# A change to a kernel

A Trainium2 kernel in Tile for eight cores. Each change is traced through the code before it is run; then its result is given, and at the end why.

## The inputs

From the reference program:

~~~python
kernel_name = 'mk_xattn_seq_d1_seqx_r8_237627'
_drawn_inputs = setup_float32
def setup_float32(seed: int=0):
    np.random.seed(seed)
    _w = jnp.asarray
    def _rec_inputs():
        import jax
        import jax.numpy as jnp
        _rk = jax.random.key(0)
        x = -0.0002928 + 1 * jax.random.normal(jax.random.fold_in(_rk, 1), (64, 64, 256), jnp.float32)
        _lenS = 64 - jax.random.randint(jax.random.fold_in(_rk, 7), (64,), 0, max(1, 64 // 4) + 1, jnp.int32)
        _lenS2 = 64 - jax.random.randint(jax.random.fold_in(_rk, 8), (64,), 0, max(1, 64 // 4) + 1, jnp.int32)
        _ctx_2048P = jax.random.normal(jax.random.fold_in(_rk, 11), (64, 16, 256), jnp.float32)
        _ctx_2048c = jax.random.dirichlet(jax.random.fold_in(_rk, 511), 0.3 * jnp.ones((16,), jnp.float32), (64, 64))
        _ctx_2048t = jnp.einsum('bsk,bkd->bsd', _ctx_2048c, _ctx_2048P)
        _ctx_2048t = _ctx_2048t * jax.lax.rsqrt(jnp.mean(jnp.square(_ctx_2048t)) + 1e-12) * 0.953939
        ctx_2048 = -1.39393e-06 + 0.999914 * (_ctx_2048t + 0.3 * jax.random.normal(jax.random.fold_in(_rk, 611), (64, 64, 256), jnp.float32))
        return (x, ctx_2048)
    x, ctx_2048 = _rec_inputs()
    def _L0_xattn_setup():
        import jax, jax.numpy as jnp
        import numpy as np
        N, C, S, S2, H, CTX = (4, 64, 256, 256, 8, 64)
        EPS = 1e-05
        key = jax.random.key(0)
        ks = jax.random.split(key, 6)
        sd = lambda fan: 1.0 / np.sqrt(fan)
        return {'input': jax.random.normal(ks[0], (N, C, S), jnp.float32), 'context': jax.random.normal(ks[1], (N, CTX, S2), jnp.float32), 'gamma': jnp.ones((C,), jnp.float32), 'beta': jnp.zeros((C,), jnp.float32), 'Wq': jax.random.normal(ks[2], (C * H, C), jnp.float32) * sd(C), 'bq': jnp.zeros((C * H,), jnp.float32), 'Wkv': jax.random.normal(ks[3], (C * H * 2, CTX), jnp.float32) * sd(CTX), 'bkv': jnp.zeros((C * H * 2,), jnp.float32), 'Wo': jax.random.normal(ks[4], (C, C * H), jnp.float32) * sd(C * H), 'bo': jnp.zeros((C,), jnp.float32)}
    _L0_xattn_all = _L0_xattn_setup()
    _L0_xattn_in = {k: v for k, v in _L0_xattn_all.items() if k in ('gamma', 'beta', 'Wq', 'bq', 'Wkv', 'bkv', 'Wo', 'bo')}
    del _L0_xattn_all
    return {'x': x, 'ctx_2048': ctx_2048, 'L0_xattn_gamma': _L0_xattn_in['gamma'], 'L0_xattn_beta': _L0_xattn_in['beta'], 'L0_xattn_Wq': _L0_xattn_in['Wq'], 'L0_xattn_bq': _L0_xattn_in['bq'], 'L0_xattn_Wkv': _L0_xattn_in['Wkv'], 'L0_xattn_bkv': _L0_xattn_in['bkv'], 'L0_xattn_Wo': _L0_xattn_in['Wo'], 'L0_xattn_bo': _L0_xattn_in['bo']}
def setup_float32(seed=0):
    import zlib
    import numpy as np
    out = dict(_drawn_inputs(seed))
    spreads = {'L0_xattn_gamma': (1.0, 0.2),
     'L0_xattn_beta': (0.0, 0.1),
     'L0_xattn_bq': (0.0, 0.1),
     'L0_xattn_bkv': (0.0, 0.1),
     'L0_xattn_bo': (0.0, 0.1)}
    factors = {}
    for name, (base, spread) in spreads.items():
        noise = np.random.default_rng([zlib.crc32(name.encode()), seed]).standard_normal(out[name].shape)
        drawn = base * np.exp(spread * noise) if base else spread * noise
        out[name] = jnp.asarray(drawn.astype(out[name].dtype))
    for name, factor in factors.items():
        out[name] = (out[name] * factor).astype(out[name].dtype)
    return out
def setup_inputs():
    return {k: jnp.asarray(v).astype(jnp.bfloat16) for k, v in setup_float32(0).items()}
~~~

## The kernel

This version passes the check below.

~~~python
from concourse import bass, mybir
BF16 = mybir.dt.bfloat16
F32 = mybir.dt.float32
ALU = mybir.AluOpType
ACTF = mybir.ActivationFunctionType
AX = mybir.AxisListType
CORES = ("core_a", "core_b", "hbm")
def input_shard_spec():
    return {"x": (CORES, None, None), "ctx_2048": (CORES, None, None)}
def kernel(tc, ins, outs):
    nc = tc.nc
    x, ctx = ins["x"], ins["ctx_2048"]
    gamma, beta = ins["L0_xattn_gamma"], ins["L0_xattn_beta"]
    wq, bq = ins["L0_xattn_Wq"], ins["L0_xattn_bq"]
    wkv, bkv = ins["L0_xattn_Wkv"], ins["L0_xattn_bkv"]
    wo, bo = ins["L0_xattn_Wo"], ins["L0_xattn_bo"]
    out = outs[0]
    from contextlib import ExitStack
    with ExitStack() as es:
        const = es.enter_context(tc.sbuf_pool(name="const", bufs=1))
        work = es.enter_context(tc.sbuf_pool(name="work", bufs=3))
        ps_s = es.enter_context(tc.psum_pool(name="ps_s", bufs=2))
        ps_z = es.enter_context(tc.psum_pool(name="ps_z", bufs=2))
        ps_t = es.enter_context(tc.psum_pool(name="ps_t", bufs=1))
        ps_f = es.enter_context(tc.psum_pool(name="ps_f", bufs=1))
        x_sb = const.tile([128, 4, 256], BF16, name="x_sb")
        for j in range(4):
            nc.sync.dma_start(out=x_sb[:, j, :], in_=x[2 * j : 2 * j + 2].rearrange("t c s -> (t c) s"))
        wq_sb = const.tile([128, 4, 64], BF16, name="wq_sb")
        nc.scalar.dma_start(out=wq_sb[:], in_=wq[:, :].rearrange("(h p) c -> p h c", p=128))
        wkv_sb = const.tile([128, 8, 64], BF16, name="wkv_sb")
        nc.scalar.dma_start(out=wkv_sb[:], in_=wkv[:, :].rearrange("(h p) c -> p h c", p=128))
        wo_sb = const.tile([64, 512], BF16, name="wo_sb")
        nc.scalar.dma_start(out=wo_sb[:], in_=wo[:, :])
        ctxd = const.tile([128, 8, 256], BF16, name="ctxd")
        for dup in range(2):
            nc.sync.dma_start(out=ctxd[64 * dup : 64 * dup + 64], in_=ctx[:, :, :].rearrange("b d s -> d b s"))
        bq_sb = const.tile([128, 4], BF16, name="bq_sb")
        bv_sb = const.tile([128, 4], BF16, name="bv_sb")
        gb_sb = const.tile([128, 3], BF16, name="gb_sb")
        nc.gpsimd.dma_start(out=bq_sb[:], in_=bq[:].rearrange("(h p) -> p h", p=128))
        for dup in range(2):
            r = slice(64 * dup, 64 * dup + 64)
            nc.gpsimd.dma_start(out=gb_sb[r, 0:1], in_=gamma[:].rearrange("(c o) -> c o", o=1))
            nc.gpsimd.dma_start(out=gb_sb[r, 1:2], in_=beta[:].rearrange("(c o) -> c o", o=1))
        nc.gpsimd.dma_start(out=bv_sb[:], in_=bkv[512:1024].rearrange("(h p) -> p h", p=128))
        for dup in range(2):
            r = slice(64 * dup, 64 * dup + 64)
            nc.gpsimd.dma_start(out=gb_sb[r, 2:3], in_=bo[:].rearrange("(c o) -> c o", o=1))
        ident = const.tile([128, 128], BF16, name="ident")
        nc.gpsimd.memset(ident[:], 1.0)
        nc.gpsimd.affine_select(
            out=ident[:], in_=ident[:], pattern=[[-1, 128]], compare_op=ALU.is_equal,
            fill=0.0, base=0, channel_multiplier=1,
        )
        blk = const.tile([128, 2, 64], F32, name="blk")
        nc.vector.memset(blk[:], 0.0)
        nc.vector.memset(blk[0:64, 0, :], 1.0 / 64)
        nc.vector.memset(blk[64:128, 1, :], 1.0 / 64)
        st = const.tile([128, 4, 2], F32, name="st")
        for j in range(4):
            bs = work.tile([128, 6], F32, name="bs")
            nc.vector.bn_stats(out=bs[:], in_=x_sb[:, j, :])
            nc.vector.bn_aggr(out=st[:, j, :], in_=bs[:])
        sq = const.tile([128, 4], F32, name="sq")
        nc.vector.tensor_tensor(out=sq[:], in0=st[:, :, 0], in1=st[:, :, 0], op=ALU.mult)
        nc.vector.tensor_tensor(out=st[:, :, 1], in0=st[:, :, 1], in1=sq[:], op=ALU.add)
        st_ps = ps_t.tile([128, 4, 2], F32, name="t_ps")
        nc.tensor.matmul(st_ps[:], lhsT=blk[:].rearrange("p a b -> p (a b)"), rhs=st[:].rearrange("p a b -> p (a b)"), start=True, stop=True)
        mu = const.tile([128, 4, 2], F32, name="mu")
        nc.vector.tensor_copy(out=mu[:], in_=st_ps[:])
        rs = const.tile([128, 4], F32, name="rs")
        sc = const.tile([128, 4], F32, name="sc")
        sh = const.tile([128, 4], F32, name="sh")
        gbf = const.tile([128, 3], F32, name="gbf")
        nc.vector.tensor_copy(out=gbf[:], in_=gb_sb[:])
        nc.vector.tensor_tensor(out=rs[:], in0=mu[:, :, 0], in1=mu[:, :, 0], op=ALU.mult)
        nc.vector.tensor_tensor(out=rs[:], in0=mu[:, :, 1], in1=rs[:], op=ALU.subtract)
        nc.vector.tensor_scalar(out=rs[:], in0=rs[:], scalar1=0.0, scalar2=1e-5, op0=ALU.max, op1=ALU.add)
        nc.scalar.activation(out=rs[:], in_=rs[:], func=ACTF.Sqrt)
        nc.vector.reciprocal(out=rs[:], in_=rs[:])
        nc.vector.tensor_scalar(out=sc[:], in0=rs[:], scalar1=gbf[:, 0:1], scalar2=None, op0=ALU.mult)
        nc.vector.tensor_tensor(out=sh[:], in0=mu[:, :, 0], in1=sc[:], op=ALU.mult)
        nc.vector.tensor_scalar(out=sh[:], in0=sh[:], scalar1=-1.0, scalar2=gbf[:, 1:2], op0=ALU.mult, op1=ALU.add)
        xn = const.tile([128, 4, 256], BF16, name="xn")
        for j in range(4):
            nc.vector.tensor_scalar(out=xn[:, j, :], in0=x_sb[:, j, :], scalar1=sc[:, j : j + 1], scalar2=sh[:, j : j + 1], op0=ALU.mult, op1=ALU.add)
        wq2 = const.tile([128, 4, 2, 64], BF16, name="wq2")
        for dup in range(2):
            nc.gpsimd.tensor_copy(out=wq2[:, :, dup, :], in_=wq_sb[:])
        a_ps = ps_s.tile([128, 2, 512], F32, name="s_ps")
        for hp in range(4):
            for par in range(2):
                r = slice(64 * par, 64 * par + 64)
                nc.tensor.matmul(
                    a_ps[:, par, 64 * hp : 64 * hp + 64],
                    lhsT=wq2[r, hp].rearrange("p a b -> p (a b)"), rhs=wkv_sb[r, hp, :], start=True, stop=True,
                )
        a_sb = const.tile([128, 4, 2, 64], BF16, name="a_sb")
        for par in range(2):
            nc.scalar.copy(out=a_sb[:, :, par, :], in_=a_ps[:, par, 0:256].rearrange("p (h d) -> p h d", h=4))
        u_ps = ps_f.tile([128, 4], F32, name="f_ps")
        for hp in range(4):
            for par in range(2):
                r = slice(64 * par, 64 * par + 64)
                nc.tensor.matmul(u_ps[r, hp : hp + 1], lhsT=wkv_sb[r, hp, :], rhs=bq_sb[r, hp : hp + 1], start=True, stop=True)
        u_sb = const.tile([128, 4], F32, name="u_sb")
        nc.vector.tensor_copy(out=u_sb[:], in_=u_ps[:])
        ctxT = const.tile([128, 8, 2, 65], BF16, name="ctxT")
        nc.gpsimd.memset(ctxT[:], 1.0)
        for g in range(2):
            c_ps = ps_z.tile([128, 8, 64], BF16, name="z_ps")
            for i in range(8):
                b, kt = 4 * g + i // 2, i % 2
                nc.tensor.transpose(c_ps[:, i, :], ctxd[0:64, b, 128 * kt : 128 * kt + 128], ident[0:64, 0:64])
            nc.vector.tensor_copy(out=ctxT[:, 4 * g : 4 * g + 4, :, 0:64], in_=c_ps[:].rearrange("p (b k) d -> p b k d", k=2))
        w_ps = ps_t.tile([128, 4, 64], BF16, name="t_ps")
        for hp in range(4):
            nc.tensor.transpose(w_ps[:, hp, :], wo_sb[:, 128 * hp : 128 * hp + 128], ident[0:64, 0:64])
        woT = const.tile([128, 4, 2, 64], BF16, name="woT")
        for dup in range(2):
            nc.vector.tensor_copy(out=woT[:, :, dup, :], in_=w_ps[:])
        b_ps = ps_f.tile([128, 4, 64], F32, name="f_ps")
        for hp in range(4):
            for par in range(2):
                r = slice(64 * par, 64 * par + 64)
                nc.tensor.matmul(b_ps[r, hp, :], lhsT=wkv_sb[r, 4 + hp, :], rhs=woT[r, hp, 0, :], start=True, stop=True)
        bt_sb = const.tile([128, 4, 64], BF16, name="bt_sb")
        nc.vector.tensor_copy(out=bt_sb[:], in_=b_ps[:])
        o_ps = ps_t.tile([128, 1], F32, name="t_ps")
        for hp in range(4):
            nc.tensor.matmul(o_ps[:], lhsT=woT[:, hp].rearrange("p a b -> p (a b)"), rhs=bv_sb[:, hp : hp + 1], start=hp == 0, stop=hp == 3)
        ob = const.tile([128, 1], F32, name="ob")
        nc.vector.tensor_tensor(out=ob[:], in0=o_ps[:], in1=gbf[:, 2:3], op=ALU.add)
        res = const.tile([128, 4, 256], BF16, name="res")
        every = [const.tile([128, 8, 256], BF16, name=f"every{j}") for j in range(4)]
        def project(j):
            g_sb = work.tile([128, 2, 4, 256], BF16, name="g_sb")
            for hq in range(2):
                g_ps = ps_s.tile([128, 2, 512], F32, name="s_ps")
                for hi in range(2):
                    for t in range(2):
                        r = slice(64 * t, 64 * t + 64)
                        nc.tensor.matmul(
                            g_ps[:, t, 256 * hi : 256 * hi + 256],
                            lhsT=a_sb[r, 2 * hq + hi].rearrange("p a b -> p (a b)"), rhs=xn[r, j, :], start=True, stop=True,
                        )
                for hi in range(2):
                    hp = 2 * hq + hi
                    nc.vector.tensor_scalar(
                        out=g_sb[:, :, hp, :], in0=g_ps[:, :, 256 * hi : 256 * hi + 256],
                        scalar1=u_sb[:, hp : hp + 1], scalar2=None, op0=ALU.add,
                    )
            return g_sb
        def attend(j, g_sb):
            zts = []
            for t in range(2):
                b = 2 * j + t
                zt = work.tile([128, 4, 256], BF16, name="zt", bufs=4)
                zts.append(zt)
                for hq in range(2):
                    ps = []
                    for kt in range(2):
                        s_ps = ps_s.tile([128, 2, 512], F32, name="s_ps")
                        for par in range(2):
                            r = slice(64 * par, 64 * par + 64)
                            nc.tensor.matmul(
                                s_ps[:, par, :], lhsT=ctxd[r, b, 128 * kt : 128 * kt + 128],
                                rhs=g_sb[r, t, 2 * hq : 2 * hq + 2, :].rearrange("p h q -> p (h q)"), start=True, stop=True,
                            )
                        p = work.tile([128, 2, 2, 256], BF16, name="p", bufs=6)
                        nc.scalar.activation(out=p[:].rearrange("p a h q -> p (a h q)"), in_=s_ps[:].rearrange("p a c -> p (a c)"), func=ACTF.Exp, scale=0.125)
                        ps.append(p)
                    t_ps = ps_t.tile([128, 2, 256], BF16, name="t_ps")
                    for qt in range(2):
                        z_ps = ps_z.tile([128, 4, 65], F32, name="z_ps")
                        for hi in range(2):
                            for par in range(2):
                                for kt in range(2):
                                    nc.tensor.matmul(
                                        z_ps[:, 2 * hi + par, :], lhsT=ps[kt][:, par, hi, 128 * qt : 128 * qt + 128],
                                        rhs=ctxT[:, b, kt, :], start=kt == 0, stop=kt == 1,
                                    )
                        rc = work.tile([128, 4], F32, name="rc")
                        nc.vector.reciprocal(out=rc[:], in_=z_ps[:, :, 64])
                        zn = work.tile([128, 4, 64], BF16, name="zn")
                        nc.vector.tensor_tensor(out=zn[:], in0=z_ps[:, :, 0:64], in1=rc[:].unsqueeze(2).to_broadcast([128, 4, 64]), op=ALU.mult)
                        for hi in range(2):
                            nc.tensor.transpose(t_ps[:, hi, 128 * qt : 128 * qt + 128], zn[:, 2 * hi : 2 * hi + 2, :].rearrange("p a d -> p (a d)"), ident[:])
                    nc.vector.tensor_copy(out=zt[:, 2 * hq : 2 * hq + 2, :], in_=t_ps[:])
            f_ps = ps_f.tile([128, 256], F32, name="f_ps")
            for hp in range(4):
                for t in range(2):
                    nc.tensor.matmul(f_ps[64 * t : 64 * t + 64, :], lhsT=bt_sb[:, hp, :], rhs=zts[t][:, hp, :], start=hp == 0, stop=hp == 3)
            nc.vector.scalar_tensor_tensor(out=res[:, j, :], in0=f_ps[:], scalar=ob[:], in1=x_sb[:, j, :], op0=ALU.add, op1=ALU.add)
        g_next = project(0)
        with tc.collective(replica_groups=[list(range(8))], shared_outs=[e[:] for e in every], sems=4) as cc:
            for j in range(4):
                g = g_next
                if j < 3:
                    g_next = project(j + 1)
                attend(j, g)
                inc = cc.remote_dma_broadcast_einops(every[j][:], res[:, j, :], remote_sem=cc.sems[j], repeat="R p f -> S p R f")
                cc.wait_inc(cc.sems[j], inc, acquire=[every[j][:]])
                for k in range(2):
                    eng = nc.sync if k else nc.gpsimd
                    for t in range(2):
                        pass
                for t in range(2):
                    o_v = out[:, :, :].rearrange("(r j t) c s -> j t c r s", r=8, t=2)
                    nc.sync.dma_start(out=o_v[j, t], in_=every[j][64 * t : 64 * t + 64])
~~~

## The check

Each version is built for the chip and then run in the instruction-level simulator with its race detector on. The run must end, and the outputs must be finite and agree with the reference within bounds. A version can fail by a data race, a semaphore race, a deadlock, NaN or inf, wrong values, a read of memory that it has not written, or a refusal by the build. The simulator fills memory that was never written with NaN and refuses most reads of bytes that still belong to an earlier tile. Tile gives a tile its slot at its first write; tiles of one tag take their slots in the order in which the code first writes them, while other ready work may be reordered; a deadlock over slots is found when the kernel is built.

## Change 1, to the kernel above

~~~diff
--- before.py
+++ after.py
@@ -1,12 +1,15 @@
+from contextlib import ExitStack
 from concourse import bass, mybir
 BF16 = mybir.dt.bfloat16
 F32 = mybir.dt.float32
 ALU = mybir.AluOpType
 ACTF = mybir.ActivationFunctionType
-AX = mybir.AxisListType
+ENG = mybir.EngineType
 CORES = ("core_a", "core_b", "hbm")
 def input_shard_spec():
     return {"x": (CORES, None, None), "ctx_2048": (CORES, None, None)}
+def col2(v):
+    return bass.AP(tensor=v.tensor, offset=v.offset, ap=[[0, 2], [1, 64], [1, 1]])
 def kernel(tc, ins, outs):
     nc = tc.nc
     x, ctx = ins["x"], ins["ctx_2048"]
@@ -15,197 +18,242 @@
     wkv, bkv = ins["L0_xattn_Wkv"], ins["L0_xattn_bkv"]
     wo, bo = ins["L0_xattn_Wo"], ins["L0_xattn_bo"]
     out = outs[0]
-    from contextlib import ExitStack
     with ExitStack() as es:
         const = es.enter_context(tc.sbuf_pool(name="const", bufs=1))
         work = es.enter_context(tc.sbuf_pool(name="work", bufs=3))
         ps_s = es.enter_context(tc.psum_pool(name="ps_s", bufs=2))
-        ps_z = es.enter_context(tc.psum_pool(name="ps_z", bufs=2))
+        ps_z = es.enter_context(tc.psum_pool(name="ps_z", bufs=1))
         ps_t = es.enter_context(tc.psum_pool(name="ps_t", bufs=1))
-        ps_f = es.enter_context(tc.psum_pool(name="ps_f", bufs=1))
+        ps_g = es.enter_context(tc.psum_pool(name="ps_g", bufs=1))
         x_sb = const.tile([128, 4, 256], BF16, name="x_sb")
-        for j in range(4):
-            nc.sync.dma_start(out=x_sb[:, j, :], in_=x[2 * j : 2 * j + 2].rearrange("t c s -> (t c) s"))
+        nc.sync.dma_start(out=x_sb[:, 0, :], in_=x[0:2].rearrange("t c s -> (t c) s"))
         wq_sb = const.tile([128, 4, 64], BF16, name="wq_sb")
         nc.scalar.dma_start(out=wq_sb[:], in_=wq[:, :].rearrange("(h p) c -> p h c", p=128))
         wkv_sb = const.tile([128, 8, 64], BF16, name="wkv_sb")
         nc.scalar.dma_start(out=wkv_sb[:], in_=wkv[:, :].rearrange("(h p) c -> p h c", p=128))
-        wo_sb = const.tile([64, 512], BF16, name="wo_sb")
-        nc.scalar.dma_start(out=wo_sb[:], in_=wo[:, :])
+        nc.sync.dma_start(out=x_sb[:, 1:4, :], in_=x[2:8].rearrange("(j t) c s -> (t c) j s", t=2))
         ctxd = const.tile([128, 8, 256], BF16, name="ctxd")
         for dup in range(2):
             nc.sync.dma_start(out=ctxd[64 * dup : 64 * dup + 64], in_=ctx[:, :, :].rearrange("b d s -> d b s"))
+        wo_sb = const.tile([64, 512], BF16, name="wo_sb")
+        nc.scalar.dma_start(out=wo_sb[:], in_=wo[:, :])
+        gb_sb = const.tile([128, 3], BF16, name="gb_sb")
         bq_sb = const.tile([128, 4], BF16, name="bq_sb")
         bv_sb = const.tile([128, 4], BF16, name="bv_sb")
-        gb_sb = const.tile([128, 3], BF16, name="gb_sb")
-        nc.gpsimd.dma_start(out=bq_sb[:], in_=bq[:].rearrange("(h p) -> p h", p=128))
         for dup in range(2):
             r = slice(64 * dup, 64 * dup + 64)
             nc.gpsimd.dma_start(out=gb_sb[r, 0:1], in_=gamma[:].rearrange("(c o) -> c o", o=1))
             nc.gpsimd.dma_start(out=gb_sb[r, 1:2], in_=beta[:].rearrange("(c o) -> c o", o=1))
+        nc.gpsimd.dma_start(out=bq_sb[:], in_=bq[:].rearrange("(h p) -> p h", p=128))
         nc.gpsimd.dma_start(out=bv_sb[:], in_=bkv[512:1024].rearrange("(h p) -> p h", p=128))
         for dup in range(2):
             r = slice(64 * dup, 64 * dup + 64)
             nc.gpsimd.dma_start(out=gb_sb[r, 2:3], in_=bo[:].rearrange("(c o) -> c o", o=1))
+        warm = const.tile([128, 512], BF16, name="warm")
+        nc.vector.memset(warm[:], 0.0)
+        blk = const.tile([128, 2, 64], F32, name="blk")
+        nc.vector.memset(blk[:], 0.0)
+        nc.vector.memset(blk[0:64, 0, :], 1.0 / 64)
+        nc.vector.memset(blk[64:128, 1, :], 1.0 / 64)
+        one = const.tile([128, 1], F32, name="one")
+        nc.vector.memset(one[:], 1.0)
+        nc.scalar.activation(out=one[:], in_=one[:], func=ACTF.Ln)
         ident = const.tile([128, 128], BF16, name="ident")
         nc.gpsimd.memset(ident[:], 1.0)
         nc.gpsimd.affine_select(
             out=ident[:], in_=ident[:], pattern=[[-1, 128]], compare_op=ALU.is_equal,
             fill=0.0, base=0, channel_multiplier=1,
         )
-        blk = const.tile([128, 2, 64], F32, name="blk")
-        nc.vector.memset(blk[:], 0.0)
-        nc.vector.memset(blk[0:64, 0, :], 1.0 / 64)
-        nc.vector.memset(blk[64:128, 1, :], 1.0 / 64)
+        a_sb = const.tile([128, 2, 4, 128], BF16, name="a_sb")
+        nc.gpsimd.memset(a_sb[:], 0.0)
+        ctxT = const.tile([128, 8, 2, 65], BF16, name="ctxT")
+        nc.gpsimd.memset(ctxT[:], 1.0)
+        w_ps = ps_s.tile([128, 2, 512], F32, name="s_ps")
+        for _ in range(8):
+            nc.tensor.matmul(w_ps[:, 0, :], lhsT=warm[:, 0:128], rhs=warm[:], start=True, stop=True)
         st = const.tile([128, 4, 2], F32, name="st")
-        for j in range(4):
-            bs = work.tile([128, 6], F32, name="bs")
-            nc.vector.bn_stats(out=bs[:], in_=x_sb[:, j, :])
-            nc.vector.bn_aggr(out=st[:, j, :], in_=bs[:])
-        sq = const.tile([128, 4], F32, name="sq")
-        nc.vector.tensor_tensor(out=sq[:], in0=st[:, :, 0], in1=st[:, :, 0], op=ALU.mult)
-        nc.vector.tensor_tensor(out=st[:, :, 1], in0=st[:, :, 1], in1=sq[:], op=ALU.add)
-        st_ps = ps_t.tile([128, 4, 2], F32, name="t_ps")
-        nc.tensor.matmul(st_ps[:], lhsT=blk[:].rearrange("p a b -> p (a b)"), rhs=st[:].rearrange("p a b -> p (a b)"), start=True, stop=True)
         mu = const.tile([128, 4, 2], F32, name="mu")
-        nc.vector.tensor_copy(out=mu[:], in_=st_ps[:])
         rs = const.tile([128, 4], F32, name="rs")
         sc = const.tile([128, 4], F32, name="sc")
-        sh = const.tile([128, 4], F32, name="sh")
+        nsh = const.tile([128, 4], F32, name="nsh")
         gbf = const.tile([128, 3], F32, name="gbf")
-        nc.vector.tensor_copy(out=gbf[:], in_=gb_sb[:])
-        nc.vector.tensor_tensor(out=rs[:], in0=mu[:, :, 0], in1=mu[:, :, 0], op=ALU.mult)
-        nc.vector.tensor_tensor(out=rs[:], in0=mu[:, :, 1], in1=rs[:], op=ALU.subtract)
-        nc.vector.tensor_scalar(out=rs[:], in0=rs[:], scalar1=0.0, scalar2=1e-5, op0=ALU.max, op1=ALU.add)
-        nc.scalar.activation(out=rs[:], in_=rs[:], func=ACTF.Sqrt)
-        nc.vector.reciprocal(out=rs[:], in_=rs[:])
-        nc.vector.tensor_scalar(out=sc[:], in0=rs[:], scalar1=gbf[:, 0:1], scalar2=None, op0=ALU.mult)
-        nc.vector.tensor_tensor(out=sh[:], in0=mu[:, :, 0], in1=sc[:], op=ALU.mult)
-        nc.vector.tensor_scalar(out=sh[:], in0=sh[:], scalar1=-1.0, scalar2=gbf[:, 1:2], op0=ALU.mult, op1=ALU.add)
         xn = const.tile([128, 4, 256], BF16, name="xn")
-        for j in range(4):
-            nc.vector.tensor_scalar(out=xn[:, j, :], in0=x_sb[:, j, :], scalar1=sc[:, j : j + 1], scalar2=sh[:, j : j + 1], op0=ALU.mult, op1=ALU.add)
-        wq2 = const.tile([128, 4, 2, 64], BF16, name="wq2")
-        for dup in range(2):
-            nc.gpsimd.tensor_copy(out=wq2[:, :, dup, :], in_=wq_sb[:])
+        def norm(js):
+            n = len(js)
+            s = slice(js[0], js[0] + n)
+            for j in js:
+                bs = work.tile([128, 6], F32, name="bs")
+                nc.vector.bn_stats(out=bs[:], in_=x_sb[:, j, :])
+                nc.vector.bn_aggr(out=st[:, j, :], in_=bs[:])
+            sq = work.tile([128, 4], F32, name="sq")
+            nc.vector.tensor_tensor(out=sq[:, 0:n], in0=st[:, s, 0], in1=st[:, s, 0], op=ALU.mult)
+            nc.vector.tensor_tensor(out=st[:, s, 1], in0=st[:, s, 1], in1=sq[:, 0:n], op=ALU.add)
+            st_ps = ps_t.tile([128, 4, 2], F32, name="t_ps")
+            nc.tensor.matmul(
+                st_ps[:, 0:n, :].rearrange("p a b -> p (a b)"), lhsT=blk[:].rearrange("p a b -> p (a b)"),
+                rhs=st[:, s, :].rearrange("p a b -> p (a b)"), start=True, stop=True,
+            )
+            nc.vector.tensor_copy(out=mu[:, s, :], in_=st_ps[:, 0:n, :])
+            nc.vector.tensor_tensor(out=rs[:, s], in0=mu[:, s, 0], in1=mu[:, s, 0], op=ALU.mult)
+            nc.vector.tensor_tensor(out=rs[:, s], in0=mu[:, s, 1], in1=rs[:, s], op=ALU.subtract)
+            nc.vector.tensor_scalar(out=rs[:, s], in0=rs[:, s], scalar1=0.0, scalar2=1e-5, op0=ALU.max, op1=ALU.add)
+            nc.scalar.activation(out=rs[:, s], in_=rs[:, s], func=ACTF.Ln)
+            nc.scalar.activation(out=rs[:, s], in_=rs[:, s], func=ACTF.Exp, scale=-0.5)
+            if js[0] == 0:
+                nc.vector.tensor_copy(out=gbf[:, 0:2], in_=gb_sb[:, 0:2])
+            nc.vector.tensor_scalar(out=sc[:, s], in0=rs[:, s], scalar1=gbf[:, 0:1], scalar2=None, op0=ALU.mult)
+            nc.vector.tensor_tensor(out=nsh[:, s], in0=mu[:, s, 0], in1=sc[:, s], op=ALU.mult)
+            nc.vector.tensor_scalar(out=nsh[:, s], in0=nsh[:, s], scalar1=gbf[:, 1:2], scalar2=None, op0=ALU.subtract)
+            for j in js:
+                nc.vector.tensor_scalar(
+                    out=xn[:, j, :], in0=x_sb[:, j, :], scalar1=sc[:, j : j + 1], scalar2=nsh[:, j : j + 1],
+                    op0=ALU.mult, op1=ALU.subtract,
+                )
+        norm([0])
         a_ps = ps_s.tile([128, 2, 512], F32, name="s_ps")
-        for hp in range(4):
-            for par in range(2):
+        for par in range(2):
+            for hp in range(4):
                 r = slice(64 * par, 64 * par + 64)
                 nc.tensor.matmul(
                     a_ps[:, par, 64 * hp : 64 * hp + 64],
-                    lhsT=wq2[r, hp].rearrange("p a b -> p (a b)"), rhs=wkv_sb[r, hp, :], start=True, stop=True,
+                    lhsT=wq_sb[r, hp, :].unsqueeze(1).to_broadcast([64, 2, 64]), rhs=wkv_sb[r, hp, :], start=True, stop=True,
                 )
-        a_sb = const.tile([128, 4, 2, 64], BF16, name="a_sb")
-        for par in range(2):
-            nc.scalar.copy(out=a_sb[:, :, par, :], in_=a_ps[:, par, 0:256].rearrange("p (h d) -> p h d", h=4))
-        u_ps = ps_f.tile([128, 4], F32, name="f_ps")
+        for t in range(2):
+            r = slice(64 * t, 64 * t + 64)
+            nc.scalar.copy(
+                out=a_sb[r, t].rearrange("p h (a d) -> p a h d", a=2),
+                in_=a_ps[r, :, 0:256].rearrange("p a (h d) -> p a h d", h=4),
+            )
+        u_ps = ps_g.tile([128, 4], F32, name="g_ps")
         for hp in range(4):
             for par in range(2):
                 r = slice(64 * par, 64 * par + 64)
                 nc.tensor.matmul(u_ps[r, hp : hp + 1], lhsT=wkv_sb[r, hp, :], rhs=bq_sb[r, hp : hp + 1], start=True, stop=True)
         u_sb = const.tile([128, 4], F32, name="u_sb")
         nc.vector.tensor_copy(out=u_sb[:], in_=u_ps[:])
-        ctxT = const.tile([128, 8, 2, 65], BF16, name="ctxT")
-        nc.gpsimd.memset(ctxT[:], 1.0)
+        gs = [const.tile([128, 2, 4, 256], BF16, name=f"g{j}") for j in range(4)]
+        for hq in range(2):
+            g_ps = ps_s.tile([128, 2, 512], F32, name="s_ps")
+            for hi in range(2):
+                for t in range(2):
+                    r = slice(64 * t, 64 * t + 64)
+                    nc.tensor.matmul(
+                        g_ps[:, t, 256 * hi : 256 * hi + 256], lhsT=a_sb[r, t, 2 * hq + hi, :], rhs=xn[r, 0, :],
+                        start=True, stop=True,
+                    )
+            for hi in range(2):
+                hp = 2 * hq + hi
+                src = g_ps[:, :, 256 * hi : 256 * hi + 256]
+                if hi == 0:
+                    nc.scalar.activation(out=gs[0][:, :, hp, :], in_=src, func=ACTF.Identity, bias=u_sb[:, hp : hp + 1])
+                else:
+                    nc.vector.tensor_scalar(out=gs[0][:, :, hp, :], in0=src, scalar1=u_sb[:, hp : hp + 1], scalar2=None, op0=ALU.add)
         for g in range(2):
             c_ps = ps_z.tile([128, 8, 64], BF16, name="z_ps")
             for i in range(8):
                 b, kt = 4 * g + i // 2, i % 2
                 nc.tensor.transpose(c_ps[:, i, :], ctxd[0:64, b, 128 * kt : 128 * kt + 128], ident[0:64, 0:64])
             nc.vector.tensor_copy(out=ctxT[:, 4 * g : 4 * g + 4, :, 0:64], in_=c_ps[:].rearrange("p (b k) d -> p b k d", k=2))
+        norm([1, 2, 3])
         w_ps = ps_t.tile([128, 4, 64], BF16, name="t_ps")
         for hp in range(4):
             nc.tensor.transpose(w_ps[:, hp, :], wo_sb[:, 128 * hp : 128 * hp + 128], ident[0:64, 0:64])
-        woT = const.tile([128, 4, 2, 64], BF16, name="woT")
-        for dup in range(2):
-            nc.vector.tensor_copy(out=woT[:, :, dup, :], in_=w_ps[:])
-        b_ps = ps_f.tile([128, 4, 64], F32, name="f_ps")
+        woT = const.tile([128, 4, 64], BF16, name="woT")
+        nc.vector.tensor_copy(out=woT[:], in_=w_ps[:])
+        b_ps = ps_g.tile([128, 4, 64], F32, name="g_ps")
         for hp in range(4):
             for par in range(2):
                 r = slice(64 * par, 64 * par + 64)
-                nc.tensor.matmul(b_ps[r, hp, :], lhsT=wkv_sb[r, 4 + hp, :], rhs=woT[r, hp, 0, :], start=True, stop=True)
+                nc.tensor.matmul(b_ps[r, hp, :], lhsT=wkv_sb[r, 4 + hp, :], rhs=woT[r, hp, :], start=True, stop=True)
         bt_sb = const.tile([128, 4, 64], BF16, name="bt_sb")
         nc.vector.tensor_copy(out=bt_sb[:], in_=b_ps[:])
         o_ps = ps_t.tile([128, 1], F32, name="t_ps")
         for hp in range(4):
-            nc.tensor.matmul(o_ps[:], lhsT=woT[:, hp].rearrange("p a b -> p (a b)"), rhs=bv_sb[:, hp : hp + 1], start=hp == 0, stop=hp == 3)
+            nc.tensor.matmul(o_ps[:], lhsT=woT[:, hp, :].unsqueeze(1).to_broadcast([128, 2, 64]), rhs=bv_sb[:, hp : hp + 1], start=hp == 0, stop=hp == 3)
         ob = const.tile([128, 1], F32, name="ob")
+        nc.vector.tensor_copy(out=gbf[:, 2:3], in_=gb_sb[:, 2:3])
         nc.vector.tensor_tensor(out=ob[:], in0=o_ps[:], in1=gbf[:, 2:3], op=ALU.add)
-        res = const.tile([128, 4, 256], BF16, name="res")
+        res = [const.tile([128, 256], BF16, name=f"res{j}") for j in range(4)]
         every = [const.tile([128, 8, 256], BF16, name=f"every{j}") for j in range(4)]
-        def project(j):
-            g_sb = work.tile([128, 2, 4, 256], BF16, name="g_sb")
-            for hq in range(2):
-                g_ps = ps_s.tile([128, 2, 512], F32, name="s_ps")
+        zt = [const.tile([128, 4, 256], BF16, name=f"zt{b}") for b in range(8)]
+        p_t, z_t, zn_t = {}, {}, {}
+        def scores(n):
+            u, kt = n // 2, n % 2
+            b, hq = u // 2, u % 2
+            s_ps = ps_s.tile([128, 2, 512], F32, name="s_ps")
+            for par in range(2):
+                r = slice(64 * par, 64 * par + 64)
+                nc.tensor.matmul(
+                    s_ps[:, par, :], lhsT=ctxd[r, b, 128 * kt : 128 * kt + 128],
+                    rhs=gs[b // 2][r, b % 2, 2 * hq : 2 * hq + 2, :].rearrange("p h q -> p (h q)"), start=True, stop=True,
+                )
+            p = p_t[n] = work.tile([128, 2, 2, 256], BF16, name="p", bufs=5)
+            nc.scalar.activation(
+                out=p[:].rearrange("p a h q -> p (a h q)"), in_=s_ps[:].rearrange("p a c -> p (a c)"), func=ACTF.Exp, scale=0.125,
+            )
+        def values(u):
+            b = u // 2
+            z = ps_z.tile([128, 2, 512], F32, name="z_ps")
+            for qt in range(2):
                 for hi in range(2):
-                    for t in range(2):
-                        r = slice(64 * t, 64 * t + 64)
-                        nc.tensor.matmul(
-                            g_ps[:, t, 256 * hi : 256 * hi + 256],
-                            lhsT=a_sb[r, 2 * hq + hi].rearrange("p a b -> p (a b)"), rhs=xn[r, j, :], start=True, stop=True,
-                        )
+                    for par in range(2):
+                        for kt in range(2):
+                            c = 65 * (2 * hi + par)
+                            nc.tensor.matmul(
+                                z[:, qt, c : c + 65], lhsT=p_t[2 * u + kt][:, par, hi, 128 * qt : 128 * qt + 128],
+                                rhs=ctxT[:, b, kt, :], start=kt == 0, stop=kt == 1,
+                            )
+            zv = z[:, :, 0:260].rearrange("p t (h d) -> p t h d", d=65)
+            rc = work.tile([128, 2, 4], F32, name="rc")
+            nc.vector.reciprocal(out=rc[:], in_=zv[:, :, :, 64])
+            zn = zn_t[u] = work.tile([128, 2, 4, 64], BF16, name="zn")
+            nc.vector.tensor_tensor(out=zn[:], in0=zv[:, :, :, 0:64], in1=rc[:].unsqueeze(3).to_broadcast([128, 2, 4, 64]), op=ALU.mult)
+        def turn(u):
+            b, hq = u // 2, u % 2
+            t_ps = ps_t.tile([128, 2, 256], BF16, name="t_ps")
+            for qt in range(2):
                 for hi in range(2):
-                    hp = 2 * hq + hi
-                    nc.vector.tensor_scalar(
-                        out=g_sb[:, :, hp, :], in0=g_ps[:, :, 256 * hi : 256 * hi + 256],
-                        scalar1=u_sb[:, hp : hp + 1], scalar2=None, op0=ALU.add,
+                    nc.tensor.transpose(
+                        t_ps[:, hi, 128 * qt : 128 * qt + 128],
+                        zn_t[u][:, qt, 2 * hi : 2 * hi + 2, :].rearrange("p a d -> p (a d)"), ident[:],
                     )
-            return g_sb
-        def attend(j, g_sb):
-            zts = []
+            nc.vector.tensor_copy(out=zt[b][:, 2 * hq : 2 * hq + 2, :], in_=t_ps[:])
+        def project(j, hp):
+            g_ps = ps_g.tile([128, 2, 256], F32, name="g_ps")
             for t in range(2):
-                b = 2 * j + t
-                zt = work.tile([128, 4, 256], BF16, name="zt", bufs=4)
-                zts.append(zt)
-                for hq in range(2):
-                    ps = []
-                    for kt in range(2):
-                        s_ps = ps_s.tile([128, 2, 512], F32, name="s_ps")
-                        for par in range(2):
-                            r = slice(64 * par, 64 * par + 64)
-                            nc.tensor.matmul(
-                                s_ps[:, par, :], lhsT=ctxd[r, b, 128 * kt : 128 * kt + 128],
-                                rhs=g_sb[r, t, 2 * hq : 2 * hq + 2, :].rearrange("p h q -> p (h q)"), start=True, stop=True,
-                            )
-                        p = work.tile([128, 2, 2, 256], BF16, name="p", bufs=6)
-                        nc.scalar.activation(out=p[:].rearrange("p a h q -> p (a h q)"), in_=s_ps[:].rearrange("p a c -> p (a c)"), func=ACTF.Exp, scale=0.125)
-                        ps.append(p)
-                    t_ps = ps_t.tile([128, 2, 256], BF16, name="t_ps")
-                    for qt in range(2):
-                        z_ps = ps_z.tile([128, 4, 65], F32, name="z_ps")
-                        for hi in range(2):
-                            for par in range(2):
-                                for kt in range(2):
-                                    nc.tensor.matmul(
-                                        z_ps[:, 2 * hi + par, :], lhsT=ps[kt][:, par, hi, 128 * qt : 128 * qt + 128],
-                                        rhs=ctxT[:, b, kt, :], start=kt == 0, stop=kt == 1,
-                                    )
-                        rc = work.tile([128, 4], F32, name="rc")
-                        nc.vector.reciprocal(out=rc[:], in_=z_ps[:, :, 64])
-                        zn = work.tile([128, 4, 64], BF16, name="zn")
-                        nc.vector.tensor_tensor(out=zn[:], in0=z_ps[:, :, 0:64], in1=rc[:].unsqueeze(2).to_broadcast([128, 4, 64]), op=ALU.mult)
-                        for hi in range(2):
-                            nc.tensor.transpose(t_ps[:, hi, 128 * qt : 128 * qt + 128], zn[:, 2 * hi : 2 * hi + 2, :].rearrange("p a d -> p (a d)"), ident[:])
-                    nc.vector.tensor_copy(out=zt[:, 2 * hq : 2 * hq + 2, :], in_=t_ps[:])
-            f_ps = ps_f.tile([128, 256], F32, name="f_ps")
+                nc.tensor.matmul(g_ps[:, t, :], lhsT=a_sb[:, t, hp, :], rhs=xn[:, j, :], start=True, stop=True)
+            nc.vector.tensor_scalar(out=gs[j][:, :, hp, :], in0=g_ps[:], scalar1=u_sb[:, hp : hp + 1], scalar2=None, op0=ALU.add)
+        o_v = out[:, :, :].rearrange("(r j t) c s -> j t c r s", r=8, t=2)
+        def finish(j, ts=(0, 1)):
+            f_ps = ps_g.tile([128, 256], F32, name="g_ps")
             for hp in range(4):
-                for t in range(2):
-                    nc.tensor.matmul(f_ps[64 * t : 64 * t + 64, :], lhsT=bt_sb[:, hp, :], rhs=zts[t][:, hp, :], start=hp == 0, stop=hp == 3)
-            nc.vector.scalar_tensor_tensor(out=res[:, j, :], in0=f_ps[:], scalar=ob[:], in1=x_sb[:, j, :], op0=ALU.add, op1=ALU.add)
-        g_next = project(0)
+                for t in ts:
+                    nc.tensor.matmul(f_ps[64 * t : 64 * t + 64, :], lhsT=bt_sb[:, hp, :], rhs=zt[2 * j + t][:, hp, :], start=hp == 0, stop=hp == 3)
+            r = slice(64 * ts[0], 64 * ts[-1] + 64)
+            nc.vector.scalar_tensor_tensor(out=res[j][r], in0=f_ps[r], scalar=ob[r], in1=x_sb[r, j, :], op0=ALU.add, op1=ALU.add)
+        def send(j):
+            inc = cc.remote_dma_broadcast_einops(every[j][:], res[j][:], remote_sem=cc.sems[j], repeat="R p f -> S p R f")
+            cc.wait_inc(cc.sems[j], inc, acquire=[every[j][:]])
+            nc.sync.dma_start(out=o_v[j, 0], in_=every[j][0:64])
+            nc.sync.dma_start(out=o_v[j, 1], in_=every[j][64:128])
         with tc.collective(replica_groups=[list(range(8))], shared_outs=[e[:] for e in every], sems=4) as cc:
-            for j in range(4):
-                g = g_next
-                if j < 3:
-                    g_next = project(j + 1)
-                attend(j, g)
-                inc = cc.remote_dma_broadcast_einops(every[j][:], res[:, j, :], remote_sem=cc.sems[j], repeat="R p f -> S p R f")
-                cc.wait_inc(cc.sems[j], inc, acquire=[every[j][:]])
-                for k in range(2):
-                    eng = nc.sync if k else nc.gpsimd
-                    for t in range(2):
-                        pass
-                for t in range(2):
-                    o_v = out[:, :, :].rearrange("(r j t) c s -> j t c r s", r=8, t=2)
-                    nc.sync.dma_start(out=o_v[j, t], in_=every[j][64 * t : 64 * t + 64])
+            with tc.manual_schedule(engines={ENG.PE, ENG.DVE, ENG.Activation}):
+                scores(0)
+                scores(1)
+                scores(2)
+                for u in range(16):
+                    if 2 * u + 3 < 32:
+                        scores(2 * u + 3)
+                    values(u)
+                    if u >= 1:
+                        turn(u - 1)
+                    if u < 12:
+                        project(u // 4 + 1, u % 4)
+                    if u % 4 == 1 and u > 4:
+                        finish(u // 4 - 1)
+                        send(u // 4 - 1)
+                    if 2 * u + 4 < 32:
+                        scores(2 * u + 4)
+                turn(15)
+                finish(3)
+                send(3)
~~~

### Trace

1. Hunks, in order.
   - Header: `ExitStack` import moved, `AX` replaced by `ENG`, `col2` added and never called.
   - Pools: `ps_z` goes to 1 buffer, `ps_f` becomes `ps_g`.
   - Loads: x is split into j=0 and j=1..3; `wo_sb` and the small loads are moved.
   - New setup: `warm`, `one`, zeroed `a_sb` [128,2,4,128], and an early `ctxT` memset.
   - `norm(js)` is called for [0] and [1,2,3], with Ln/Exp in place of Sqrt/reciprocal and `nsh` in place of `sh`.
   - `wq2` and the doubled `woT` give way to broadcast `lhsT`.
   - `gs` and `zt` become const tiles, and `res` is split into four const tiles.
   - The main loop becomes `scores`, `values`, `turn`, `project`, `finish` and `send` under `tc.manual_schedule`.

2. PSUM space. `s_ps` [128,2,512] F32 is 4096 B, 2 banks, times 2 buffers = 4. `z_ps` is now [128,2,512] F32, 2 banks, 1 buffer = 2. `t_ps` is at most 1024 B, 1 bank. `g_ps` is at most [128,2,256] F32 = 2048 B, 1 bank. The sum is 8 of 8. The largest SBUF tiles are `gs` 16 KiB, `zt` 16 KiB, `every` 16 KiB and `p` 10 KiB per partition, far below the limit.

3. The x load. `x[2:8].rearrange("(j t) c s -> (t c) j s", t=2)` has t stride 16384 = 64 × c stride 256, so (t c) is one dimension. The shape [128,3,256] equals that of `x_sb[:, 1:4, :]`. Row 64t+c, slot j holds sample 2j+t, the old layout.

4. `norm` values and first reads. For [0], n=1 and s=0:1; `sq[:, 0:1]` and `st_ps[:, 0:1, :]` are written before they are read. For [1,2,3], n=3 and s=1:4. Columns 3 of `sq` and `st_ps` stay unwritten, and no line reads them. `gbf[:, 0:2]` is written in the first call, while column 2 is written by `gbf[:, 2:3]` just before `ob`. The value exp(-0.5·ln(v+1e-5)) is the inverse root, and the `max` with 0 keeps Ln's input at 1e-5 or more. `nsh` = mu·sc − beta, and x·sc − nsh = (x−mu)·sc + beta. The signs agree with the old `sh`.

5. `a_sb`. `a_ps[(dup c), par, 64hp+d]` comes from `wq_sb[r, hp, :]` broadcast to [64,2,64], 128 stationary columns with c repeated, which is what `wq2` held. Is a zero-step stationary operand legal? An operand is a start and step/count pairs per the Trainium skill's SBUF page; [0,2],[1,64] fits that form, and partitions still come from dim 0. No printed line forbids it; some uncertainty stays with the build. The copy `a_sb[r, t]...p a h d` from `a_ps[r, :, 0:256]` writes [64,2,4,64] on both sides, with d inside a inside h. Row half t of plane t is filled and the other half remains zero from the gpsimd memset, which is earlier in the code and overlaps, so it is ordered by the tracked write-after-write.

6. Does `project` mix the two samples when it uses all 128 rows? `lhsT=a_sb[:, t, hp, :]` has zero rows for the other sample, and `xn[:, j, :]` is finite there, so the extra products are 0. Both t matmuls write one bank, columns 0:256 and 256:512. With 64-row operands these would be two different row tiles in one bank × quadrant, the collision the Trainium skill's PSUM page describes. The full-height operands avoid it. In the hand-unrolled j=0 projection the operands are 64 rows high, but t selects different banks of `s_ps`. The same separation holds for `a_ps` and `scores` through `par`.

7. Reads of j=0's `g_ps` go to ScalarE for hi=0 and to VectorE for hi=1, in the same two banks. Can they collide? Both are accesses to one tile, and Tile serializes same-bank pairs of two engines within a tensor, so they are ordered. The bias `u_sb[:, hp:hp+1]` is [128,1] F32, and `u_sb` is copied just above.

8. `values(u)`. Column c = 65·(2hi+par) gives 0, 65, 130, 195; the end is 260 of 512 in each bank. Each group runs kt=0 with start, then kt=1, before the next group begins, so a later start clears only bits of finished groups and leaves their data. `zv` covers 0:260, all written. `rc` is [128,2,4], and its broadcast is [128,2,4,64]. The multiply has three free dimensions and one PSUM input, within VectorE's three-pattern layout.

9. Ordering in the manual block: is any read placed before its write? `scores(n)` needs `gs[n//8]`, heads 2hq and 2hq+1, with u'=n//2.
   - First: scores(8), at the end of u=2, needs gs[1] heads 0 and 1, projected at u=0 and u=1.
   - scores(10), at the end of u=3, needs heads 2 and 3; head 3 is `project(1, 3)` at u=3, placed before `scores(2*u+4)`.
   - Middle: scores(16), at the end of u=6, needs gs[2] heads 0 and 1 from u=4 and u=5.
   - Last: scores(26), at the end of u=11, needs gs[3] head 3 from `project(3, 3)` at u=11.
   All writes precede the reads.

10. Slots in fixed engine order: can a cycle form? `p` has 5 slots. scores(5) at u=1 takes p0's slot, read last by values(0) at u=0. scores(6) takes p1's, also values(0). At general u, scores(2u+3) needs p(2u−2), read by values(u−1), and scores(2u+4) needs p(2u−1), likewise values(u−1). For u=14, scores(31) needs p26, read by values(13). Every wait points backwards. `s_ps` for n waits for exp n−2, whose own matmuls are earlier.

11. The single `z_ps` slot: values(u) waits for the `zn` multiply of u−1, already earlier on VectorE. turn(u−1) waits for the same multiply, and `t_ps` for the previous copy on VectorE. VectorE's reciprocal of u waits for PE's values(u), which precedes turn(u−1) on PE. `zn` has 3 buffers and at most 2 live. `g_ps` passes between project and finish; each has its VectorE consumer directly after it. No backward edge closes a loop. Setup tiles of the same tags come first in code order, so `o_ps` and `b_ps` free their slots ahead of `turn` and `project`.

12. `finish`. finish(0) at u=5 needs turns 0..3; turn(3) is at u=4. finish(1) at u=9 needs turn(7), from u=8. finish(2) at u=13 needs turn(11), from u=12. finish(3) follows turn(15). For default `ts`, r is 0:128, and all of `res[j]` is written. Interleaved t groups write different quadrant pairs of the bank, whose bits are independent.

13. `send`. `res[j][:]` is [128,256], the shape of the old `res[:, j, :]`. Each j uses its own `cc.sems[j]` once, and `wait_inc` acquires `every[j]` ahead of the two output DMAs. Each output view is [64,8,256]. The four calls come at u=5, 9, 13 and the end, the same on every core. `cc` is bound before `send` is called. The internals of `tc.manual_schedule` are not printed.

14. Remaining names. `ENG` members name the three engines. The `w_ps` warm tile is written from zeroed `warm` and never read; rebinding the name later creates a different tile. `one` is 1.0 before Ln.

15. Weighing: no fault followed from the data, slots, banks or semaphores. The riskiest new access is scores(10) reading gs[1] head 3, closed by `project(u // 4 + 1, u % 4)` standing ahead of `scores(2 * u + 4)`. What remains is build acceptance of the zero-step stationary operand and of the manual schedule. The forecast is a pass.

Verdict before the run: it passes the check (chance of passing: 84 in 100).

### Result

The version was refused by the build.

~~~text
AssertionError: matmul: the stationary operand (lhsT) lowers to [[256, 64], [0, 2], [1, 64]], which must be a [K, M] pattern with exactly one free dimension (got 3 dims including the partition dim); slice or rearrange lhsT so its free dims merge (the compiler back end: "RHS AP can only have one free dimension")
~~~

## Trying a fix

The build says that a stationary operand must have one free dimension. The printed pattern `[[256, 64], [0, 2], [1, 64]]` is `wq_sb[r, hp, :].unsqueeze(1).to_broadcast([64, 2, 64])`: a row of 4 × 64 = 256 elements, 64 partitions, a zero-step count of 2, then 64 columns. Steps 0 and 1 cannot merge. The change dropped `wq2`, whose two copies lay side by side and merged to `[1, 128]`. `woT[:, hp, :].unsqueeze(1).to_broadcast([128, 2, 64])` in the `o_ps` matmul has the same slip with 128 partitions. A repair can fill both 64-row output halves from a plain 64-column operand. One matmul per half does so and keeps `wq2` and the doubled `woT` away, where restoring them would undo the change's saving.

~~~diff
--- before.py
+++ after.py
@@ -115,8 +115,9 @@
             for hp in range(4):
                 r = slice(64 * par, 64 * par + 64)
-                nc.tensor.matmul(
-                    a_ps[:, par, 64 * hp : 64 * hp + 64],
-                    lhsT=wq_sb[r, hp, :].unsqueeze(1).to_broadcast([64, 2, 64]), rhs=wkv_sb[r, hp, :], start=True, stop=True,
-                )
+                for dup in range(2):
+                    nc.tensor.matmul(
+                        a_ps[64 * dup : 64 * dup + 64, par, 64 * hp : 64 * hp + 64],
+                        lhsT=wq_sb[r, hp, :], rhs=wkv_sb[r, hp, :], start=True, stop=True,
+                    )
         for t in range(2):
             r = slice(64 * t, 64 * t + 64)
@@ -170,5 +171,6 @@
         o_ps = ps_t.tile([128, 1], F32, name="t_ps")
         for hp in range(4):
-            nc.tensor.matmul(o_ps[:], lhsT=woT[:, hp, :].unsqueeze(1).to_broadcast([128, 2, 64]), rhs=bv_sb[:, hp : hp + 1], start=hp == 0, stop=hp == 3)
+            for dup in range(2):
+                nc.tensor.matmul(o_ps[64 * dup : 64 * dup + 64, :], lhsT=woT[:, hp, :], rhs=bv_sb[:, hp : hp + 1], start=hp == 0, stop=hp == 3)
         ob = const.tile([128, 1], F32, name="ob")
         nc.vector.tensor_copy(out=gbf[:, 2:3], in_=gb_sb[:, 2:3])
~~~

Both operands now have one free dimension, `[1, 64]`. The two halves of `a_ps` and `o_ps` lie in different quadrants, so the start of one half leaves the other half's sum alone, as in `finish`. In `a_ps`, `par` still selects the bank, so different row tiles stay in different banks. No tile or slot is added. The risk left is a fault in the manual schedule or the multi-dimensional copies that the refusal hid; a pass is likelier. Chance of passing: 82 in 100.

The patched version passed the check.

The run confirms that the build takes both split products and that the results agree with the reference; the patched version was not run on a chip. It cures the fault for the check. Neither hunk was tested alone, so a refusal of the `woT` operand on its own is not proven. The patch issues 16 matmuls into `a_ps` instead of 8, and 8 into `o_ps` instead of 4.

## Why change 1 failed

The rule comes from the build's message: the free dimensions of `lhsT` must merge into one. Two of them merge only when the outer step equals the inner step times the inner count, which a repeated axis in front of a longer run never meets. Before the change, real copies in `wq2` and `woT` let `rearrange("p a b -> p (a b)")` yield one contiguous run of 128.

On a chip. The build refuses this version, so no program exists and nothing reaches a chip.

The trace in hindsight. Step 5 went wrong. It asked whether a zero-step stationary operand is legal and answered "[0,2],[1,64] fits that form", taking the general step/count form of an operand for the rule of a matmul's `lhsT`. Its "No printed line forbids it" rests on the absence of a rule. It weighed only the `wq_sb` operand, and no step tried the `woT` one.

The printed code gave a hint. Each `lhsT` of the passing kernel that has two free dimensions is flattened, as in `wq2[r, hp].rearrange("p a b -> p (a b)")`, and `wq2` was a real copy, which made the merge possible. That habit does not prove the rule, but it was reason to write out the new operand's pairs.

Step 15 did name this operand as a remaining build risk, yet ranked `scores(10)` as the riskiest access. Steps 2 and 9 hold: the PSUM sum is 8 of 8 banks, and `project(1, 3)` precedes `scores(10)`.

To carry over. When a change replaces a materialised duplicate with a zero-step broadcast as a matmul's `lhsT`, write out its step/count pairs and check that the free dimensions merge into one; a step of 0 in front of a longer run never does.
